# A change to a kernel

A Trainium2 kernel in raw Bass. Each change is traced through the code before it is run; then its result is given, and at the end why.

## The inputs

From the reference program:

~~~python
kernel_name = 'mk_decoder_postln_d1_seqx_r8_646e5b'
~~~

The reference program's inputs, by name, type and shape:

~~~text
x: float32 [32, 64, 128]
ctx_1024: float32 [32, 64, 128]
L0_attn_w_qkv: float32 [128, 384]
L0_attn_b_qkv: float32 [384]
L0_attn_w_out: float32 [128, 128]
L0_attn_b_out: float32 [128]
L0_xattn_Wq: float32 [128, 128]
L0_xattn_Wk: float32 [128, 128]
L0_xattn_Wv: float32 [128, 128]
L0_ffn_clip_x: float32 [1]
L0_ffn_clip_down: float32 [1]
L0_ffn_w_gate: float32 [352, 128]
L0_ffn_w_up: float32 [352, 128]
L0_ffn_w_down: float32 [128, 352]
~~~

## The kernel

This version passes the check below. Parts that the changes do not touch are left out, as marked.

~~~python
from contextlib import ExitStack
import concourse.bass as bass
from concourse import mybir
F32 = mybir.dt.float32
BF16 = mybir.dt.bfloat16
ALU = mybir.AluOpType
ACT = mybir.ActivationFunctionType
AX = mybir.AxisListType
P = 128
B, T, C = 32, 64, 128
H, HD = 16, 8
PAIRS = B // 2
GROUPS = 4
GP = PAIRS // GROUPS
GT = 2 * GP * T
STAGES = 2 * GROUPS
TILES = B * T // P
I_FF = 352
CHUNKS = [128, 128, 96]
SCALE = float(HD) ** -0.5
QMAX = 127.0
ROUND = 1.5 * 2.0 ** 23
EPS = 1e-5
TERMS = 6
PIECES = 3
ROWS = TERMS * 2 * HD
MROWS = 2 * PIECES
KW, QW = GT * 2, GT
SMAX = 8
MAX_AFTER = [(0, 1, 2), (3, 4, 5), (6, 7)] + [()] * 5
def is_self(G):
    return G < GROUPS
def side_work(G):
    work = []
    if G >= 2:
        work += [(("x1T" if is_self(G - 2) else "x2T", G - 2), 0)]
    if G >= 2 and G + 2 < STAGES:
        work += [(("q", G + 2), 1)]
    if G + 2 < STAGES:
        work += [(("v", G + 2), 1)]
    if G >= 1 and is_self(G - 1):
        work += [(("attT", G - 1), 2)]
    if G + 1 < STAGES:
        work += [(("max", G + 1), 3)]
    if G >= 1 and is_self(G - 1):
        work += [(("y", G - 1), 4)]
    if G + 3 < STAGES:
        work += [(("k", G + 3), 6)]
    if G == 0:
        work += [(("q", 3), 6)]
    if G == STAGES - 1:
        work += [(("x2T", G - 1), 8)]
    if G == 2:
        work += [(("wguT", 0), 6), (("wdT", 0), 6), (("wds", 0), 6)]
    return sorted(work, key=lambda w: w[1])
NORMS = [4] * (2 * GROUPS - 1) + [2] * 2 + [4] * 4
NORM_X2 = GROUPS
NORM_OUT = 2 * GROUPS + 1
def misc_units():
    order = []
    order.extend([("k", 0), ("q", 0), ("v", 0), ("bias", 0), ("k", 1), ("q", 1), ("max", 0), ("k", 2), ("q", 2), ("v", 1)])
    for G in range(STAGES):
        for i in range(9):
            order.extend(name for name, at in side_work(G) if at == i)
    order.extend([("x2Ta", 0), ("x2Tb", 0), ("xmaxT", 0), ("xmaxB", 0)])
    return {name: n for n, name in enumerate(order)}
def decoder_layer(nc, xT, ctxT, x_lane, w_qkv, b_qk, b_v, w_out, b_out, w_cross, clip_x, clip_down,
                  w_gate, w_up, w_down, ident, causal, ones_rows, out):
    unit = misc_units()
    with ExitStack() as ctx:
        def sb(name, shape, dt=F32):
            return ctx.enter_context(nc.sbuf_tensor(name, shape, dt))
        def ps(name, shape):
            return ctx.enter_context(nc.psum_tensor(name, shape, F32))
        def sem(name):
            return ctx.enter_context(nc.semaphore(name))
        k_dram = nc.dram_tensor("k_pieces", (STAGES, PIECES, 2, P, KW // 2), BF16, kind="Internal").ap()
        q_dram = nc.dram_tensor("q_pieces", (STAGES, PIECES, 2, P, QW // 2), BF16, kind="Internal").ap()
        m_dram = nc.dram_tensor("max_pieces", (STAGES, 2, PIECES, 32, P), BF16, kind="Internal").ap()
        XT = sb("XT", [P, GROUPS, GT])
        CT = sb("CT", [P, GROUPS, GT])
        X1T = sb("X1T", [P, GROUPS, GT])
        X0 = sb("X0", [P, 2, PAIRS // 2, C])
        X1 = sb("X1", [P, 2, PAIRS // 2, C])
        X2 = sb("X2", [P, 2, PAIRS // 2, C])
        X2T = XT[:].rearrange("p g x -> p (g x)")
        kst = [sb(f"k_stack{i}", [P, H * KW // 2], BF16) for i in range(3)]
        qst = [sb(f"q_stack{i}", [P, H * QW // 2], BF16) for i in range(3)]
        vbd = [sb(f"v_blocks{i}", [P, GP, H, 32]) for i in range(3)]
        KP = sb("k_cut", [P, PIECES, KW], BF16)
        QP = sb("q_cut", [P, PIECES, QW], BF16)
        qf, kf = sb("q_full", [P, GT]), sb("k_full", [P, GT])
        mx = sb("neg_max", [P, 64])
        MP = sb("max_split", [64, PIECES, P], BF16)
        m_rest = sb("max_rest", [64, P])
        PT = [sb(f"probs{i}", [P, GT]) for i in range(4)]
        OT = sb("att_lanes", [P, 2, 16, 32])
        rsum = sb("sum_inverse", [P, 2, 16, 2])
        ON = sb("att_norm", [P, 4, C])
        AT = sb("att_T", [P, GT])
        stats, mv = sb("stats", [P, 4, 6]), sb("mean_var", [P, 2, 4, 2])
        rstd, shift, minus_half = sb("rstd", [P, 2, 4]), sb("minus_mean_rstd", [P, 2, 4]), sb("minus_half", [P, 4])
        var_eps, neg_mean = sb("var_eps", [P, 2, 4]), sb("neg_mean", [P, 2, 4])
        Wqkv, Wout, Wx = sb("Wqkv", [P, 3 * C]), sb("Wout", [P, C]), sb("Wx", [P, 3 * C])
        bqk, bv, bo = sb("bqk", [P, 2]), sb("bv", [P, 1]), sb("bo", [P, C])
        bv_cols = sb("bv_cols", [P, P])
        idf, idb = sb("ident_f32", [P, P]), sb("ident_bf16", [P, P], BF16)
        causal_f = sb("causal_f32", [P, 2, T])
        mask_max, mask_exp = sb("mask_max", [P, GT], BF16), sb("mask_exp", [P, GT], BF16)
        clips, sig = sb("clips", [P, 2]), sb("sig", [P, 2])
        WGU, WD = sb("w_gate_up", [P, 6, C]), sb("w_down", [P, I_FF])
        wmax, wscale, winv = sb("w_max", [P, 7]), sb("w_scale", [P, 7]), sb("w_inv", [P, 7])
        WGUq, WDq = sb("w_gate_up_q", [P, 6, C], BF16), sb("w_down_q", [P, I_FF], BF16)
        WguT, WdT = sb("WguT", [P, 2 * I_FF], BF16), sb("WdT", [P, 3, C], BF16)
        diag, wd_row = sb("diag", [P, P]), sb("wd_row", [P, C])
        ones = sb("ones", [P, P])
        xmax, gmax = sb("x_absmax", [P, GROUPS + 1]), sb("abs_max", [P, 4])
        hmax = sb("h_absmax", [P, 12])
        qscale = sb("q_scale", [P, 4])
        gu_scale = sb("gu_scale", [P, 6])
        magic, spare = sb("magic", [P, 1]), sb("spare", [P, 1])
        Xq = sb("Xq", [P, TILES * P], BF16)
        act_silu = PT[0:2]
        h_all = kst[0][:].bitcast(F32).rearrange("p (t x) -> p t x", x=GT)
        h_more = kst[1][:].bitcast(F32).rearrange("p (t x) -> p t x", x=GT)
        hq = kst[2][:].rearrange("p (t x) -> p t x", x=GT)
        h_round = [qst[i][:].bitcast(F32) for i in range(2)]
        def h_of(n):
            return h_all[:, n, :] if n < 8 else h_more[:, n - 8, :]
        SM = [ps(f"scores_max{i}", [P, 512]) for i in range(2)]
        SE = [ps(f"scores_exp{i}", [P, 512]) for i in range(2)]
        OP = [ps(f"att{i}", [P, 512]) for i in range(2)]
        MI = [ps(f"misc{i}", [P, 512]) for i in range(2)]
        xt_in = [sem(f"xt_in{g}") for g in range(GROUPS)]
        ct_in = [sem(f"ct_in{g}") for g in range(GROUPS)]
        w_in, ident_in, x0_in, wx_in, bias_in, ffn_in = (
            sem(n) for n in ("w_in", "ident_in", "x0_in", "wx_in", "bias_in", "ffn_in"))
        ones_in = sem("ones_in")
        consts_set = sem("consts_set")
        masks_set = sem("masks_set")
        rows_clear = sem("rows_clear")
        bias_ready = sem("bias_ready")
        bv_ready = sem("bv_ready")
        bias_added = sem("bias_added")
        misc_ready = sem("misc_ready")
        misc_free = [sem("misc_free0"), sem("misc_free1")]
        smax_ready, smax_free = sem("smax_ready"), sem("smax_free")
        sexp_ready, exp_done, pv_done = sem("sexp_ready"), sem("exp_done"), sem("pv_done")
        att_free = sem("att_free")
        k_split, q_split = sem("k_split"), sem("q_split")
        k_stored, q_stored = sem("k_stored"), sem("q_stored")
        stack_in = [sem(f"stack_in{i}") for i in range(3)]
        mp_ready, mp_stored = sem("mp_ready"), sem("mp_stored")
        max_in = [sem(f"max_in{i}") for i in range(3)]
        on_ready = sem("on_ready")
        var_ready = sem("var_ready")
        rstd_ready = sem("rstd_ready")
        pool_step = sem("pool_step")
        normed = sem("normed")
        y_scaled, out_sum = sem("y_scaled"), sem("out_sum")
        wq_ready = sem("wq_ready")
        sig_exp = sem("sig_exp")
        gmax_ready = sem("gmax_ready")
        qscale_ready = sem("qscale_ready")
        round_done, xq_ready = sem("round_done"), sem("xq_ready")
        gate_ready, silu_done, h_done = sem("gate_ready"), sem("silu_done"), sem("h_done")
        hround_done, hq_ready = sem("hround_done"), sem("hq_ready")
        down_ready = sem("down_ready")
        stored = sem("stored")
        dve_step = sem("dve_step")
        block = ctx.enter_context(nc.Block())
        def group_tiles(x, g, us=(0, 1)):
            return [x[:, b, 2 * g + u, :] for b in range(2) for u in us]
        def norm_tiles(n):
            if n < NORM_X2:
                return group_tiles(X1, n)
            if n < NORM_X2 + GROUPS - 1:
                return group_tiles(X2, n - NORM_X2)
            if n < NORM_OUT:
                return group_tiles(X2, GROUPS - 1, (n - NORM_OUT + 2,))
            flat = X1[:].rearrange("p b u c -> p (b u) c")
            return [flat[:, 4 * (n - NORM_OUT) + i, :] for i in range(4)]
        def wait_read(engine, name):
            engine.wait_ge(misc_free[unit[name] % 2], unit[name] // 2 + 1)
        def pairs(x):
            return x[:].rearrange("p (n b t) -> p n b t", b=2, n=GP)
        def by_half(t):
            return QP[:, t, :].rearrange("p (b n t) -> p n b t", b=2, n=GP)
        def diagonal(t):
            base = KP[:, t, :]
            return bass.AP(base.tensor, base.offset, [list(base.ap[0]), [P, GP], [GP * P + T, 2], [1, T]])
        def copy_x2t(read, name, g, u0, u1):
            m = read(name)
            cols = X2T.rearrange("c (b u x) -> c b u x", b=2, x=P)[:, :, 2 * g + u0:2 * g + u1, :]
            mm = nc.scalar.activation(cols, m[:, 0:2 * P * (u1 - u0)].rearrange("c (b u x) -> c b u x", b=2, x=P), ACT.Copy)
            mm.then_inc(misc_free[unit[name] % 2], 1)
        @block.sync
        def _(sp):
            sp.dma_start(XT[:, 0], xT[:, 0]).then_inc(xt_in[0], 16)
            sp.dma_start(Wqkv[:], w_qkv).then_inc(w_in, 16)
            sp.dma_start(bqk[:], b_qk).then_inc(w_in, 16)
            sp.dma_start(idf[:], ident).then_inc(ident_in, 16)
            sp.dma_start(causal_f[:], causal).then_inc(ident_in, 16)
            def load_ones(i):
                sp.dma_start(kst[i][ROWS:P, :].rearrange("r (n x) -> r n x", x=4 * P),
                             ones_rows.bitcast(BF16).rearrange("r (n x) -> r n x", n=1).to_broadcast((P - ROWS, GP * H // 4, 4 * P))
                             ).then_inc(ones_in, 16)
            load_ones(0)
            sp.dma_start(XT[:, 1], xT[:, 1]).then_inc(xt_in[1], 16)
            def store_k(G):
                sp.wait_ge(k_split, G + 1)
                sp.dma_start(k_dram[G].rearrange("t b p x -> p (t b) x"),
                             KP[:].rearrange("p t (b x) -> p (t b) x", b=2)).then_inc(k_stored, 16)
            def store_q(G):
                sp.wait_ge(q_split, G + 1)
                sp.dma_start(q_dram[G].rearrange("t b p x -> p (t b) x"),
                             QP[:].rearrange("p t (b x) -> p (t b) x", b=2)).then_inc(q_stored, 16)
            def load_k(G):
                sp.wait_ge(k_stored, 16 * (G + 1))
                if G >= 3:
                    sp.wait_ge(sexp_ready, 8 * (G - 2))
                kd = k_dram[G].rearrange("t b (d h) x -> (t b d) (h x)", h=H)
                row = 0
                for pieces in (3, 2, 1):
                    n = pieces * 2 * HD
                    sp.dma_start(kst[G % 3][row:row + n, :], kd[0:n]).then_inc(stack_in[G % 3], 16)
                    row += n
            def load_q(G):
                sp.wait_ge(q_stored, 16 * (G + 1))
                qd = q_dram[G].rearrange("t b (d h) x -> (t b d) (h x)", h=H)
                for r, piece in enumerate((0, 0, 0, 1, 1, 2)):
                    sp.dma_start(qst[G % 3][16 * r:16 * r + 16, :],
                                 qd[16 * piece:16 * piece + 16]).then_inc(stack_in[G % 3], 16)
            def move_max(G):
                sp.wait_ge(mp_ready, G + 1)
                for b in range(2):
                    sp.dma_start(m_dram[G, b].rearrange("t r x -> r t x"),
                                 MP[32 * b:32 * b + 32]).then_inc(mp_stored, 16)
                sp.wait_ge(mp_stored, 32 * (G + 1))
                sp.dma_start(qst[G % 3][ROWS:ROWS + MROWS, :],
                             m_dram[G].rearrange("b t r x -> (b t) (r x)")).then_inc(max_in[G % 3], 16)
# ... lines 242 to 277 left out
        CONSTS = 4 + 3 + 6
# ... lines 279 to 291 left out
            def clear_rows(G):
                if G >= 3:
                    pool.wait_ge(sexp_ready, 8 * (G - 2))
                nc.gpsimd.memset(qst[G % 3][ROWS:P, :].bitcast(F32), 0.0).then_inc(rows_clear, 1)
                pool.wait_ge(rows_clear, G + 1)
# ... lines 297 to 304 left out
            def norm_factors(n):
                k, tiles = n % 2, slice(0, NORMS[n])
                pool.wait_ge(var_ready, n + 1)
                if n >= 2:
                    pool.wait_ge(normed, n - 1)
                nc.gpsimd.tensor_tensor(rstd[:, k, tiles], var_eps[:, k, tiles], minus_half[:, tiles],
                                        ALU.pow).then_inc(pool_step, 1)
                pool.wait_ge(pool_step, n + 1)
                nc.gpsimd.tensor_tensor(shift[:, k, tiles], neg_mean[:, k, tiles], rstd[:, k, tiles],
                                        ALU.mult).then_inc(rstd_ready, 1)
                pool.wait_ge(rstd_ready, n + 1)
            for G in range(STAGES):
                if 3 <= G + 1 < STAGES:
                    clear_rows(G + 1)
                if G >= 1:
                    norm_factors(G - 1)
            norm_factors(STAGES - 1)
            norm_factors(STAGES)
            x1f, x2f = (x[:].rearrange("p b u c -> p (b u) c") for x in (X1, X2))
            for n in range(4):
                pool.wait_ge(y_scaled, n + 1)
                t = x1f[:, 4 * n:4 * n + 4, :]
                nc.gpsimd.tensor_tensor(t, t, x2f[:, 4 * n:4 * n + 4, :], ALU.add).then_inc(out_sum, 1)
                norm_factors(NORM_OUT + n)
        @block.tensor
        def _(pe):
            def claim(name):
                n = unit[name]
                if n >= 2:
                    pe.wait_ge(misc_free[n % 2], n // 2)
                return MI[n % 2]
            def project_k(G):
                if G == 0:
                    pe.wait_ge(w_in, 32)
                if G == GROUPS:
                    pe.wait_ge(wx_in, 32)
                g = G % GROUPS
                w, x = (Wqkv, XT) if is_self(G) else (Wx, CT)
                pe.wait_ge((xt_in if is_self(G) else ct_in)[g], 16)
                m = claim(("k", G))
                nc.tensor.matmul(m[:], w[:, C:2 * C], x[:, g], start=True, stop=True).then_inc(misc_ready, 1)
            def project_q(G):
                g = G % GROUPS
                w, x = (Wqkv, XT) if is_self(G) else (Wx, X1T)
                m = claim(("q", G))
                if not is_self(G):
                    wait_read(pe, ("x1T", g))
                nc.tensor.matmul(m[:], w[:, 0:C], x[:, g], start=True, stop=True).then_inc(misc_ready, 1)
            def project_v(G):
                g = G % GROUPS
                w, x = (Wqkv, XT) if is_self(G) else (Wx, CT)
                m = claim(("v", G))
                for bp in range(GP):
                    mm = nc.tensor.matmul(m[:, bp * C:(bp + 1) * C], x[:, g, bp * P:(bp + 1) * P],
                                          w[:, 2 * C:3 * C], start=True, stop=True)
                mm.then_inc(misc_ready, 1)
            def bias_row():
                m = claim(("bias", 0))
                pe.wait_ge(wx_in, 32)
                pe.wait_ge(bv_ready, 1)
                nc.tensor.matmul(m[:, 0:C], bv_cols[:], Wout[:], start=True, stop=True).then_inc(misc_ready, 1)
            def scores_max(G, i):
                q, k = qst[G % 3], kst[G % 3]
                if i == 0:
                    pe.wait_ge(stack_in[G % 3], 16 * 9 * (G // 3 + 1))
                    pe.wait_ge(rows_clear, G + 1)
                if i == 0 and G < 3:
                    pe.wait_ge(ones_in, 16 * (G + 1))
                if i == 0 and G == 0:
                    pe.wait_ge(masks_set, 3)
                u, h0 = i // 4, 4 * (i % 4)
                n = SMAX * G + i
                s = SM[n % 2]
                if n >= 2:
                    pe.wait_ge(smax_free, n - 1)
                if is_self(G):
                    nc.tensor.matmul(s[:], idb[:], mask_max[:], start=True, stop=False, skip_group_check=True)
                for h in range(h0, h0 + 4):
                    for a in range(2):
                        bp = 2 * u + a
                        mm = nc.tensor.matmul(
                            s[64 * a:64 * a + 64, (h - h0) * P:(h - h0 + 1) * P],
                            q[:, h * 256 + bp * T:h * 256 + bp * T + T],
                            k[:, h * 512 + bp * P:h * 512 + bp * P + P],
                            start=not is_self(G), stop=True, skip_group_check=True)
                mm.then_inc(smax_ready, 1)
            def max_rows(G):
                m = claim(("max", G))
                pe.wait_ge(smax_free, SMAX * (G + 1))
                nc.tensor.transpose(m[0:64, 0:P], mx[:], idf[:]).then_inc(misc_ready, 1)
            def scores_exp(G, i):
                bp, h0 = i // 2, 8 * (i % 2)
                n = 8 * G + i
                s = SE[n % 2]
                q, k = qst[G % 3], kst[G % 3]
                if i == 0:
                    pe.wait_ge(max_in[G % 3], 16 * (G // 3 + 1))
                if n >= 2:
                    pe.wait_ge(exp_done, n - 1)
                if is_self(G):
                    nc.tensor.matmul(s[:], idb[:], mask_exp[:], start=True, stop=False, skip_group_check=True)
                for h in range(h0, h0 + 8):
                    mm = nc.tensor.matmul(s[:, (h - h0) * T:(h - h0 + 1) * T],
                                          k[:, h * 512 + bp * P:h * 512 + bp * P + P],
                                          q[:, h * 256 + bp * T:h * 256 + bp * T + T],
                                          start=not is_self(G), stop=True, skip_group_check=True)
                mm.then_inc(sexp_ready, 1)
            def values(G, i):
                bp, h0 = i // 2, 8 * (i % 2)
                n = 8 * G + i
                if i == 0:
                    wait_read(pe, ("v", G))
                    if G == 0:
                        pe.wait_ge(consts_set, CONSTS)
                if G >= 1:
                    if is_self(G) and i < 2:
                        pe.wait_ge(att_free, 2 * G - 1 + i)
                    if not is_self(G) and i in (0, 4):
                        pe.wait_ge(att_free, 2 * G - 1 + i // 4)
                pe.wait_ge(exp_done, n + 1)
                for h in range(h0, h0 + 8):
                    if is_self(G):
                        strip, bank, col = bp, h // 8, (h % 8) * T
                    else:
                        strip, bank, col = h // 4, bp // 2, (bp % 2) * 256 + (h % 4) * T
                    mm = nc.tensor.matmul(OP[bank][32 * strip:32 * strip + 32, col:col + T], vbd[G % 3][:, bp, h, :],
                                          PT[n % 4][:, (h - h0) * T:(h - h0 + 1) * T], start=True, stop=True,
                                          skip_group_check=True)
                mm.then_inc(pv_done, 1)
            def transposes(name, waits, tiles):
                m = claim(name)
                for s, v in waits:
                    pe.wait_ge(s, v)
                for i, t in enumerate(tiles):
                    mm = nc.tensor.transpose(m[:, i * P:(i + 1) * P], t, idf[:])
                mm.then_inc(misc_ready, 1)
            def out_projection(g):
                m = claim(("y", g))
                wait_read(pe, ("attT", g))
                for t in range(4):
                    mm = nc.tensor.matmul(m[:, t * C:(t + 1) * C],
                                          AT[:, t * P:(t + 1) * P], Wout[:], start=True, stop=True)
                mm.then_inc(misc_ready, 1)
            def ffn_weights():
                m = claim(("wguT", 0))
                pe.wait_ge(wq_ready, 3)
                mb = m[:].bitcast(BF16)
                for i, (slot, rows) in enumerate(((0, P), (1, P), (4, 96), (2, P), (3, P), (5, 96))):
                    col = (i // 3) * I_FF + (i % 3) * P
                    mm = nc.tensor.transpose(mb[:, col:col + rows], WGUq[0:rows, slot, :], idb[0:rows, 0:rows])
                mm.then_inc(misc_ready, 1)
                m = claim(("wdT", 0))
                mb = m[:].bitcast(BF16)
                for i, rows in enumerate(CHUNKS):
                    mm = nc.tensor.transpose(mb[0:rows, i * P:(i + 1) * P], WDq[:, i * P:i * P + rows], idb[:])
                mm.then_inc(misc_ready, 1)
                m = claim(("wds", 0))
                nc.tensor.matmul(m[:, 0:C], ones[:], diag[:], start=True, stop=True).then_inc(misc_ready, 1)
            def side(name, G):
                kind, g = name
                if kind == "k":
                    project_k(g)
                elif kind == "q":
                    project_q(g)
                elif kind == "v":
                    project_v(g)
                elif kind == "max":
                    max_rows(g)
                elif kind == "attT":
                    transposes(name, [(on_ready, g + 1)], [ON[:, t, :] for t in range(4)])
                elif kind == "y":
                    out_projection(g)
                elif kind == "x1T":
                    transposes(name, [(normed, g + 1)], group_tiles(X1, g))
                elif kind == "x2T":
                    transposes(name, [(normed, g + 1)], group_tiles(X2, g - GROUPS))
                elif kind == "wguT":
                    ffn_weights()
            project_k(0)
            project_q(0)
            project_v(0)
            bias_row()
            project_k(1)
            project_q(1)
            for i in range(SMAX):
                scores_max(0, i)
            pe.wait_ge(ident_in, 32)
            max_rows(0)
            project_k(2)
            project_q(2)
            project_v(1)
            for G in range(STAGES):
                for i in range(8):
                    scores_exp(G, i)
                    if i >= 1:
                        values(G, i - 1)
                    if G + 1 < STAGES:
                        for n in MAX_AFTER[i]:
                            scores_max(G + 1, n)
                    for name, at in side_work(G):
                        if at == i:
                            side(name, G)
                values(G, 7)
                for name, at in side_work(G):
                    if at == 8:
                        side(name, G)
            last = GROUPS - 1
            for u, name in enumerate(("x2Ta", "x2Tb")):
                transposes((name, 0), [(normed, STAGES + u)], group_tiles(X2, last, (u,)))
            def spread_max(m_row, m_col, source, step):
                pe.wait_ge(gmax_ready, step)
                nc.tensor.transpose(m_row, source, idf[:]).then_inc(misc_ready, 1)
                pe.wait_ge(gmax_ready, step + 1)
                nc.tensor.matmul(m_col, ones[0:1, :], gmax[0:1, 1:2] if step == 1 else gmax[0:1, 3:4],
                                 start=True, stop=True).then_inc(misc_ready, 1)
            mr, mc = claim(("xmaxT", 0)), MI[unit[("xmaxB", 0)] % 2]
            pe.wait_ge(misc_free[unit[("xmaxB", 0)] % 2], unit[("xmaxB", 0)] // 2)
            spread_max(mr[0:1, 0:P], mc[:, 0:1], gmax[:, 0:1], 1)
            for n in range(12):
                tc, ic = n // 3, n % 3
                rows = CHUNKS[ic]
                if ic == 0:
                    pe.wait_ge(xq_ready, tc + 1)
                if n == 0:
                    wait_read(pe, ("wguT", 0))
                if n >= 2:
                    pe.wait_ge(h_done, n - 1)
                for i, dst in enumerate((SM, SE)):
                    mm = nc.tensor.matmul(dst[n % 2][0:rows, :], WguT[:, i * I_FF + ic * P:i * I_FF + ic * P + rows],
                                          Xq[:, tc * 512:(tc + 1) * 512], start=True, stop=True)
                mm.then_inc(gate_ready, 1)
            spread_max(mr[0:1, P:2 * P], mc[:, 1:2], gmax[:, 2:3], 3)
            down_banks = [OP[0], OP[1], SM[0], SM[1]]
            for n in range(4):
                pe.wait_ge(hq_ready, n + 1)
                if n == 0:
                    wait_read(pe, ("wdT", 0))
                for t in range(4):
                    for ic, rows in enumerate(CHUNKS):
                        mm = nc.tensor.matmul(down_banks[n][:, t * C:(t + 1) * C],
                                              hq[0:rows, 3 * n + ic, t * P:(t + 1) * P], WdT[0:rows, ic, :],
                                              start=(ic == 0), stop=(ic == 2))
                mm.then_inc(down_ready, 1)
        @block.scalar
        def _(act):
            def read(name):
                act.wait_ge(misc_ready, unit[name] + 1)
                return MI[unit[name] % 2]
            def take_k(G):
                if G == 0:
                    act.wait_ge(w_in, 32)
                    act.wait_ge(consts_set, 1)
                if G >= 1:
                    act.wait_ge(k_split, G)
                    act.wait_ge(k_stored, 16 * G)
                bias = bqk[:, 1:2] if is_self(G) else 0.0
                m = read(("k", G))
                nc.scalar.activation(diagonal(0), pairs(m), ACT.Identity, bias=bias)
                nc.scalar.activation(kf[:], m[:], ACT.Identity, bias=bias).then_inc(misc_free[unit[("k", G)] % 2], 1)
            def take_q(G):
                if G >= 1:
                    act.wait_ge(q_split, G)
                    act.wait_ge(q_stored, 16 * G)
                bias = bqk[:, 0:1] if is_self(G) else 0.0
                m = read(("q", G))
                nc.scalar.activation(by_half(0), pairs(m), ACT.Identity, bias=bias)
                nc.scalar.activation(qf[:], m[:], ACT.Identity, bias=bias).then_inc(misc_free[unit[("q", G)] % 2], 1)
            def place_v(G):
                m = read(("v", G))
                if G == 0:
                    act.wait_ge(consts_set, CONSTS)
                if G >= 3:
                    act.wait_ge(pv_done, 8 * (G - 2))
                for b in range(2):
                    half = slice(64 * b, 64 * b + 64)
                    mm = nc.scalar.activation(
                        vbd[G % 3][half].rearrange("p n h x -> p (n h) x")[:, :, 8 * b:8 * b + 8],
                        m[half, :].rearrange("p (n d) -> p n d", d=HD), ACT.Copy)
                mm.then_inc(misc_free[unit[("v", G)] % 2], 1)
            def exps(G, i):
                n = 8 * G + i
                act.wait_ge(sexp_ready, n + 1)
                if n >= 4:
                    act.wait_ge(pv_done, n - 3)
                nc.scalar.activation(PT[n % 4][:], SE[n % 2][:], ACT.Exp, scale=SCALE).then_inc(exp_done, 1)
            def normalise(n):
                act.wait_ge(rstd_ready, n + 1)
                for t, x in enumerate(norm_tiles(n)):
                    mm = nc.scalar.activation(x, x, ACT.Identity, bias=shift[:, n % 2, t:t + 1],
                                              scale=rstd[:, n % 2, t:t + 1])
                mm.then_inc(normed, 1)
            act.dma_start(Wout[:], w_out).then_inc(wx_in, 16)
            act.dma_start(Wx[:], w_cross).then_inc(wx_in, 16)
            act.dma_start(bv[:], b_v).then_inc(bias_in, 16)
            act.dma_start(bo[:], b_out.partition_broadcast(P)).then_inc(bias_in, 16)
            take_k(0)
            take_q(0)
            place_v(0)
            take_k(1)
            take_q(1)
            take_k(2)
            take_q(2)
            place_v(1)
            for G in range(STAGES):
                for i in range(9):
                    if i < 8:
                        exps(G, i)
                    if i == 8 and G >= 1:
                        normalise(G - 1)
                    for (kind, g), at in side_work(G):
                        if at != i:
                            continue
                        if kind == "k":
                            take_k(g)
                        elif kind == "q":
                            take_q(g)
                        elif kind == "v":
                            place_v(g)
                        elif kind == "attT":
                            m = read(("attT", g))
                            for t in range(4):
                                b, u = t // 2, t % 2
                                src = m[:, b * 256:(b + 1) * 256].rearrange("c (h n q) -> c n h q", n=GP, h=2)
                                mm = nc.scalar.activation(
                                    AT[:, t * P:(t + 1) * P].rearrange("c (h q a) -> c a h q", a=2, h=2),
                                    src[:, 2 * u:2 * u + 2], ACT.Copy)
                            mm.then_inc(misc_free[unit[("attT", g)] % 2], 1)
                        elif kind == "x1T":
                            m = read(("x1T", g))
                            for b in range(2):
                                mm = nc.scalar.activation(
                                    X1T[:, g].rearrange("c (u a b t) -> c b u a t", u=2, a=2, b=2)[:, b],
                                    m[:, b * 256:(b + 1) * 256].rearrange("c (u t a) -> c u a t", u=2, a=2), ACT.Copy)
                            mm.then_inc(misc_free[unit[("x1T", g)] % 2], 1)
                        elif kind == "x2T":
                            copy_x2t(read, ("x2T", g), g - GROUPS, 0, 2)
                        elif kind == "wguT":
                            m = read(("wguT", 0))
                            mm = nc.scalar.activation(WguT[:], m[:].bitcast(BF16)[:, 0:2 * I_FF], ACT.Copy)
                            mm.then_inc(misc_free[unit[("wguT", 0)] % 2], 1)
                        elif kind == "wdT":
                            m = read(("wdT", 0))
                            mb = m[:].bitcast(BF16)
                            nc.scalar.activation(WdT[:, 0:2, :], mb[:, 0:2 * P].rearrange("p (n c) -> p n c", n=2), ACT.Copy)
                            mm = nc.scalar.activation(WdT[0:96, 2, :], mb[0:96, 2 * P:3 * P], ACT.Copy)
                            mm.then_inc(misc_free[unit[("wdT", 0)] % 2], 1)
                    if G == 3 and i == 0:
                        act.wait_ge(ffn_in, 16 * 7)
                        nc.scalar.activation(sig[:], clips[:], ACT.Exp, scale=-1.0).then_inc(sig_exp, 1)
            nc.scalar.activation(spare[:], magic[:], ACT.Silu)
            for u, name in enumerate(("x2Ta", "x2Tb")):
                normalise(STAGES - 1 + u)
                copy_x2t(read, (name, 0), GROUPS - 1, u, u + 1)
            act.wait_ge(qscale_ready, 1)
            for n in range(4):
                nc.scalar.activation(h_round[n // 2][:, (n % 2) * 512:(n % 2 + 1) * 512], X2T[:, n * 512:(n + 1) * 512],
                                     ACT.Identity, bias=magic[:], scale=qscale[:, 1:2]).then_inc(round_done, 1)
            for n in range(12):
                rows, ic = CHUNKS[n % 3], n % 3
                slot = (0, 1, 4)[ic]
                act.wait_ge(gate_ready, n + 1)
                if n >= 2:
                    act.wait_ge(h_done, n - 1)
                nc.scalar.activation(act_silu[n % 2][0:rows, :], SM[n % 2][0:rows, :], ACT.Silu,
                                     scale=gu_scale[0:rows, slot:slot + 1]).then_inc(silu_done, 1)
            act.wait_ge(qscale_ready, 2)
            for n in range(4):
                for j in range(3 * n, 3 * n + 3):
                    rows = CHUNKS[j % 3]
                    nc.scalar.activation(h_of(j)[0:rows, :], h_of(j)[0:rows, :], ACT.Identity, bias=magic[0:rows, :],
                                         scale=qscale[0:rows, 3:4]).then_inc(hround_done, 1)
            for n in range(4):
                normalise(NORM_OUT + n)
        @block.vector
        def _(dve):
            steps = [0]
            V = nc.vector
            def chained(ins):
                steps[0] += 1
                ins.then_inc(dve_step, 1)
                dve.wait_ge(dve_step, steps[0])
            def read(name):
                dve.wait_ge(misc_ready, unit[name] + 1)
                return MI[unit[name] % 2]
            def split(G, name):
                wait_read(dve, (name, G))
                full, piece = (qf, by_half) if name == "q" else (kf, diagonal)
                chained(V.tensor_tensor(pairs(full), pairs(full), piece(0), ALU.subtract))
                chained(V.tensor_copy(piece(1), pairs(full)))
                V.tensor_tensor(piece(2), pairs(full), piece(1), ALU.subtract).then_inc(q_split if name == "q" else k_split, 1)
            def reduce_max(G, first, last):
                for i in range(first, last):
                    u, h0 = i // 4, 4 * (i % 4)
                    n = SMAX * G + i
                    dve.wait_ge(smax_ready, n + 1)
                    if i == 0 and G >= 1:
                        dve.wait_ge(misc_ready, unit[("max", G - 1)] + 1)
                    dst = mx[:].rearrange("p (b h u) -> p h b u", h=H, u=2)[:, h0:h0 + 4, :, u]
                    V.tensor_reduce(dst, SM[n % 2][:].rearrange("p (h b k) -> p h b k", h=4, b=2), AX.X, ALU.max,
                                    negate=True).then_inc(smax_free, 1)
            def split_max(G):
                m = read(("max", G))
                if G >= 1:
                    dve.wait_ge(mp_stored, 32 * G)
                chained(V.tensor_copy(MP[:, 0, :], m[0:64, 0:P]))
                mm = V.tensor_tensor(m_rest[:], m[0:64, 0:P], MP[:, 0, :], ALU.subtract)
                mm.then_inc(misc_free[unit[("max", G)] % 2], 1)
                wait_read(dve, ("max", G))
                chained(V.tensor_copy(MP[:, 1, :], m_rest[:]))
                V.tensor_tensor(MP[:, 2, :], m_rest[:], MP[:, 1, :], ALU.subtract).then_inc(mp_ready, 1)
            def take_att(G, bank):
                dve.wait_ge(pv_done, 8 * G + (7 + bank if is_self(G) else 4 * (bank + 1)))
                if is_self(G):
                    src = OP[bank][:].rearrange("p (n q) -> p n q", q=32)
                else:
                    src = OP[bank][:].rearrange("p (a m q) -> p q m a", a=2, m=16)
                V.transpose(OT[:, bank], src).then_inc(att_free, 1)
                dve.wait_ge(att_free, 2 * G + bank + 1)
# ... lines 723 to 735 left out
            def moments(n):
                for t, x in enumerate(norm_tiles(n)):
                    mm = V.bn_stats(stats[:, t, :], x)
                if n >= 2:
                    dve.wait_ge(rstd_ready, n - 1)
                chained(mm)
                k, tiles = n % 2, slice(0, NORMS[n])
                for t in range(NORMS[n]):
                    mm = V.bn_aggr(mv[:, k, t, :], stats[:, t, :])
                chained(mm)
                V.tensor_scalar(neg_mean[:, k, tiles], mv[:, k, tiles, 0], -1.0, None, ALU.mult)
                V.tensor_scalar(var_eps[:, k, tiles], mv[:, k, tiles, 1], EPS, None, ALU.add).then_inc(var_ready, 1)
            def group(x, g):
                return x[:, :, 2 * g:2 * g + 2, :].rearrange("p b u c -> p b (u c)")
            def finish_self(g):
                m = read(("y", g))
                if g == 0:
                    dve.wait_ge(bias_added, 4)
                mm = V.tensor_tensor(group(X1, g), m[:].rearrange("p (b x) -> p b x", b=2), group(X0, g), ALU.add)
                mm.then_inc(misc_free[unit[("y", g)] % 2], 1)
                wait_read(dve, ("y", g))
                moments(g)
            def finish_cross(g, n, us=(0, 1)):
# ... lines 759 to 762 left out
                for b in range(2):
                    mm = V.tensor_tensor(X2[:, b, 2 * g + u0:2 * g + u1, :].rearrange("p u (q d) -> p (u q) d", d=HD),
                                         t[:, :, 8 * b:8 * b + 8],
                                         r[:, :, b:b + 1].to_broadcast((P, 16 * len(us), HD)), ALU.mult)
                chained(mm)
                x1, x2 = (x[:, :, 2 * g + u0:2 * g + u1, :].rearrange("p b u c -> p b (u c)") for x in (X1, X2))
                chained(V.tensor_tensor(x2, x2, x1, ALU.add))
                moments(n)
            def abs_max(g, n, us=(0, 1)):
                dve.wait_ge(normed, n + 1)
                x = X2[:, :, 2 * g + us[0]:2 * g + us[-1] + 1, :].rearrange("p b u c -> p b (u c)")
                return V.tensor_reduce(xmax[:, n - NORM_X2:n - NORM_X2 + 1], x, AX.XY, ALU.max, apply_absolute_value=True)
            def quantise_weights():
                dve.wait_ge(ffn_in, 16 * 7)
                parts = [(slice(0, P), slice(0, 4)), (slice(0, 96), slice(4, 6))]
                for r, s in parts:
                    V.tensor_reduce(wmax[r, s], WGU[r, s, :], AX.X, ALU.max, apply_absolute_value=True)
                chained(V.tensor_reduce(wmax[:, 6:7], WD[:], AX.X, ALU.max, apply_absolute_value=True))
                for r, s in parts + [(slice(0, P), slice(6, 7))]:
                    mm = V.tensor_scalar(wscale[r, s], wmax[r, s], 1.0 / QMAX, None, ALU.mult)
# ... lines 783 to 786 left out
                for slot in range(6):
                    r = slice(0, P) if slot < 4 else slice(0, 96)
                    mm = V.tensor_scalar(WGU[r, slot, :], WGU[r, slot, :], winv[r, slot:slot + 1], ROUND, ALU.mult, ALU.add)
                mm = V.tensor_scalar(WD[:], WD[:], winv[:, 6:7], ROUND, ALU.mult, ALU.add)
                chained(mm)
                for w in [WGU[r, s, :] for r, s in parts] + [WD[:]]:
                    mm = V.tensor_scalar(w, w, ROUND + QMAX, ROUND - QMAX - 1, ALU.min, ALU.max)
                chained(mm)
                for q, w in [(WGUq[r, s, :], WGU[r, s, :]) for r, s in parts]:
# ... lines 796 to 798 left out
            def clamp(dst, src, src_ready, first, done, every):
                for n in range(len(dst) + 1):
                    if n < len(dst):
                        dve.wait_ge(src_ready, first + n + 1)
                        steps[0] += 1
                        V.tensor_scalar(dst[n], src[n], ROUND + QMAX, ROUND, ALU.min, ALU.subtract).then_inc(dve_step, 1)
                    if n >= 1:
                        dve.wait_ge(dve_step, steps[0] - (n < len(dst)))
                        mm = V.tensor_scalar(dst[n - 1], dst[n - 1], -QMAX - 1, None, ALU.max)
                        if n % every == 0:
                            mm.then_inc(done, 1)
# ... lines 810 to 827 left out
            for G in range(STAGES):
# ... lines 829 to 845 left out
                if G >= 1:
                    if is_self(G - 1):
                        finish_self(G - 1)
                    else:
                        finish_cross(G - 1 - GROUPS, G - 1)
                if G + 3 < STAGES:
# ... lines 852 to 870 left out
            chained(abs_max(GROUPS - 1, STAGES, (1,)))
            V.tensor_reduce(gmax[:, 0:1], xmax[:], AX.X, ALU.max).then_inc(gmax_ready, 1)
            m_row = read(("xmaxT", 0))
            V.tensor_reduce(gmax[0:1, 1:2], m_row[0:1, 0:P], AX.X, ALU.max).then_inc(gmax_ready, 1)
            m_col = read(("xmaxB", 0))
            chained(V.tensor_scalar(qscale[:, 0:1], m_col[:, 0:1], sig[:, 0:1], 1.0 / QMAX, ALU.mult, ALU.mult))
# ... lines 877 to 883 left out
            for n in range(13):
# ... lines 885 to 889 left out
                if n >= 1:
                    rows = CHUNKS[(n - 1) % 3]
                    dve.wait_ge(h_done, n)
                    mm = V.tensor_reduce(hmax[0:rows, n - 1:n], h_of(n - 1)[0:rows, :], AX.X, ALU.max,
                                         apply_absolute_value=True)
            chained(mm)
            V.tensor_reduce(gmax[:, 2:3], hmax[:], AX.X, ALU.max).then_inc(gmax_ready, 1)
            dve.wait_ge(misc_ready, len(unit) + 1)
            V.tensor_reduce(gmax[0:1, 3:4], m_row[0:1, P:2 * P], AX.X, ALU.max).then_inc(gmax_ready, 1)
            dve.wait_ge(misc_ready, len(unit) + 2)
            chained(V.tensor_scalar(qscale[:, 2:3], m_col[:, 1:2], sig[:, 1:2], 1.0 / QMAX, ALU.mult, ALU.mult))
            V.reciprocal(qscale[:, 3:4], qscale[:, 2:3]).then_inc(qscale_ready, 1)
# ... lines 902 to 904 left out
            def quantise_h(n):
                units = range(3 * n, 3 * n + 3)
                clamp([hq[0:CHUNKS[j % 3], j, :] for j in units], [h_of(j)[0:CHUNKS[j % 3], :] for j in units],
                      hround_done, 3 * n, hq_ready, 3)
            def scale_y(n):
                dve.wait_ge(down_ready, n + 1)
                V.tensor_tensor(x1f[:, 4 * n:4 * n + 4, :], down_banks[n][:].rearrange("p (n c) -> p n c", c=C),
                                wd_row[:].rearrange("p (n c) -> p n c", n=1).to_broadcast((P, 4, C)),
                                ALU.mult).then_inc(y_scaled, 1)
            def out_moments(n):
                dve.wait_ge(out_sum, n + 1)
                moments(NORM_OUT + n)
# ... lines 917 to 928 left out
def kernel(x, ctx_1024, L0_attn_w_qkv, L0_attn_b_qkv, L0_attn_w_out, L0_attn_b_out, L0_xattn_Wq, L0_xattn_Wk,
# ... lines 930 to 933 left out
    def by_group(a):
        a = np.asarray(a).reshape(2, GROUPS, GP, T, C)
        return a.transpose(4, 1, 2, 0, 3).reshape(C, GROUPS, GT)
    def by_channel(w):
        return np.asarray(w).reshape(C, H, HD).transpose(0, 2, 1).reshape(C, C)
    x_lane = np.asarray(x).reshape(TILES, 2, T, C).transpose(2, 1, 0, 3).reshape(P, TILES, C)
    wqkv = [np.asarray(L0_attn_w_qkv)[:, i * C:(i + 1) * C] for i in range(3)]
# ... lines 941 to 959 left out
    args = [nc.dram_tensor(n, a.shape, mybir.dt.from_np(a.dtype), kind="ExternalInput").ap() for n, a in arrays.items()]
    args.append(nc.dram_tensor("out_lane", (P, TILES, C), F32, kind="ExternalOutput").ap())
    decoder_layer(nc, *args)
    got = np.asarray(run(nc, [arrays], core_ids=[0]).results[0]["out_lane"])
    return got.reshape(T, 2, TILES, C).transpose(2, 1, 0, 3).reshape(B, T, C)
~~~

## The check

Each version is built for the chip and then run in the instruction-level simulator with its race detector on. The run must end, and the outputs must be finite and agree with the reference within bounds. A version can fail by a data race, a semaphore race, a deadlock, NaN or inf, wrong values, a read of memory that it has not written, or a refusal by the build. The simulator fills memory that was never written with NaN and refuses most reads of bytes that still belong to an earlier tile. The race detector takes semaphore waits and drains, with what follows from them, as order. Queue order serves between TensorE's matmuls and transposes, except in the row-tile case below; on another engine it does not order a compute instruction's write after an earlier compute instruction's read, whatever the distance. It also counts as data races, when nothing orders them, two engines on one PSUM bank and 32-partition quadrant, reads included; two matmuls from different row tiles of one tiling mode into one bank and quadrant; and two Pool instructions in which different Q7 cores both read or both write the same 16 partitions, the cores being counted from each operand's start partition. A wait on an engine's compute instruction covers its earlier compute instructions. Most reads of SBUF or PSUM bytes last written under another tensor's name are refused, padding included.

## Change 1, to the kernel above

~~~diff
--- before.py
+++ after.py
@@ -27,7 +27,11 @@
 MROWS = 2 * PIECES
 KW, QW = GT * 2, GT
 SMAX = 8
-MAX_AFTER = [(0, 1, 2), (3, 4, 5), (6, 7)] + [()] * 5
+def max_units(G, i):
+    if G + 1 == STAGES:
+        return ()
+    table = [(0, 1, 2, 3), (4, 5), (6, 7)] if G == 0 else [(), (0, 1), (2, 3), (4, 5), (6, 7)]
+    return table[i] if i < len(table) else ()
 def is_self(G):
     return G < GROUPS
 def side_work(G):
@@ -41,7 +45,7 @@
     if G >= 1 and is_self(G - 1):
         work += [(("attT", G - 1), 2)]
     if G + 1 < STAGES:
-        work += [(("max", G + 1), 3)]
+        work += [(("max", G + 1), 2 if G == 0 else 3)]
     if G >= 1 and is_self(G - 1):
         work += [(("y", G - 1), 4)]
     if G + 3 < STAGES:
@@ -495,12 +499,11 @@
             project_v(1)
             for G in range(STAGES):
                 for i in range(8):
+                    for n in max_units(G, i):
+                        scores_max(G + 1, n)
                     scores_exp(G, i)
                     if i >= 1:
                         values(G, i - 1)
-                    if G + 1 < STAGES:
-                        for n in MAX_AFTER[i]:
-                            scores_max(G + 1, n)
                     for name, at in side_work(G):
                         if at == i:
                             side(name, G)
~~~

### Trace

1. The diff, hunk by hunk.
- Hunk 1: `MAX_AFTER` is replaced by `max_units(G, i)`. It sets at which `i` TensorE issues `scores_max(G + 1, n)`. It touches banks `SM[0]`, `SM[1]`, semaphores `smax_ready`, `smax_free`, `stack_in`, `rows_clear`, `ones_in`.
- Hunk 2: `side_work` places `("max", G + 1)` at 2 for `G == 0` and at 3 otherwise. It touches `misc_units`, the `MI` banks, `misc_ready`, and the place of `max_rows`.
- Hunk 3: in the TensorE loop, `scores_max` moves from behind `scores_exp`/`values` to in front of `scores_exp` at the same `i`.

2. Does the new position of "max" renumber the `MI` units? `misc_units` appends names by `i` from 0 to 8. For `G = 0` the list is `("v", 2)` at 1, `("max", 1)` at 2, then `("k", 3)` and `("q", 3)` at 6. Before the change, max stood at 3, with nothing else at 2 or 3. The order is v2, max1, k3, q3 in both versions. The initial ten names take units 0 to 9, so v2 is 10, max1 is 11, k3 is 12 and q3 is 13, as before. For `G >= 1` the position stays 3. Bank parity and the thresholds of `misc_free` do not move, which closes the question.

3. Is a removed guard missing? The old loop had `if G + 1 < STAGES`. The new function has `if G + 1 == STAGES: return ()`. With `G` from 0 to 7, both skip only `G = 7`. For `i` of 5 to 7 the new function returns `()`. Each stage 1 to 7 still gets its eight units, in order 0 to 7. Closed.

4. `G = 0` on TensorE. At `i = 0` it issues `scores_max(1, 0..3)`, n = 8 to 11, before `scores_exp(0, 0)`. Unit 8 waits for `stack_in[1]` at 144, `rows_clear` at 2, `ones_in` at 32, and `smax_free` at 7. Unit 11 waits for `smax_free` at 10, that is, for the reductions of units 8 and 9.
The printed `reduce_max(1, ...)` needs `smax_ready` at n + 1 and, at unit 0, `misc_ready` at `unit[("max", 0)] + 1` = 7. TensorE has already issued `max_rows(0)` before the loop. Could the vector queue sit behind a `pv_done` wait here? The lines 829 to 845 that order its stage loop are left out, so no claim is made from them. Nothing printed closes a cycle in this first trip.

5. The rest of `G = 0`. At `i = 1` come units 12 and 13. At `i = 2` come units 14 and 15, and only then the side work. `max_rows(1)` runs at `i = 2` and waits:
`pe.wait_ge(smax_free, SMAX * (G + 1))`, which is 16. All sixteen units, 0 to 15, are already in the TensorE queue. The count can be reached, so stage 0 is consistent with its new position 2.

6. Do the moved matmuls endanger a bank or stack? `scores_max` writes `SM[n % 2]` and keeps `pe.wait_ge(smax_free, n - 1)`, which covers the reduction of unit n - 2, the last reader of that bank. `scores_exp` uses `SE`, a different pair of tensors, with its own `exp_done` wait. The stack of stage G + 1 is guarded inside `scores_max` at `i == 0` by `stack_in` and `rows_clear`. Those waits moved with the call. No race opens there.

7. A middle trip, `G = 1`. Its table is `[(), (0, 1), (2, 3), (4, 5), (6, 7)]`. For stage 2, n = 16 + unit:
- `i = 0`: none.
- `i = 1`: n = 16, 17.
- `i = 2`: n = 18, 19.
- `i = 3`: n = 20, 21, then `scores_exp(1, 3)`, `values(1, 2)`, then the side work at 3.
- `i = 4`: n = 22, 23.
The side work at 3 contains `("max", 2)`, from `2 if G == 0 else 3`. Does `max_rows(2)` find all its reductions possible?

8. `max_rows(2)` executes `pe.wait_ge(smax_free, SMAX * (G + 1))` with `G = 2`, so it waits for 24. The only printed increment of `smax_free` is in `reduce_max`, one per unit, after `dve.wait_ge(smax_ready, n + 1)`. `smax_ready` rises by one per `scores_max`. After n = 21 it is 22 at most, so the reduction of unit 22 waits for 23 and cannot start. `smax_free` therefore stops at 22 at most.
TensorE stands at its wait for 24. Units 22 and 23, which alone could supply the missing two, are issued at `i = 4`, behind that wait in the same instruction stream. The Trainium skill on PSUM and TensorE describes matmuls as starting and completing in program order, with only weight loads pulled ahead, so they cannot pass the wait.

9. Could a left-out line supply the two counts? The reduction of a stage is done by `reduce_max` on `SM`, and each call waits for its own `smax_ready`. The hidden vector lines choose only where the calls stand, and any order of them meets the same missing matmuls. The cycle is TensorE on `smax_free` 24, VectorE on `smax_ready` 23, TensorE again.

10. The last trips. `G = 6` has the same table and position 3, so it would wait for 64 with 62 reachable. `G = 7` has no max work. Stages 1 to 6 all carry the mismatch, and `G = 1` meets it first.

11. Weighing. The unit numbering, the guards, the `SM` waits and stage 0 hold on the printed lines. The certain fault is at `G = 1, i = 3`: the transpose of `mx` is queued before the last two score units it waits for. It does not depend on timing. No printed line points to a race ahead of it. The forecast is a run that stops in stage 1 with TensorE and VectorE waiting on each other.

Verdict before the run: it deadlocks (chance of passing: 2 in 100).

### Result

The version deadlocked.

~~~text
DeadlockException: Deadlock detected!
simulate(): machine quiescent with 44 timeline(s) still parked — deadlock:
  core 0 I-145: parked on SemWait { wait: SyncWait { sync_type: semaphore, id: 137, ant_name: Some("mp_ready"), wait_mode: sem_ge_imm, wait_value: Some(3), wait_reg: None }, receive_overhead_ns: 0 }
  core 0 I-2646: parked on SemWait { wait: SyncWait { sync_type: semaphore, id: 126, ant_name: Some("sexp_ready"), wait_mode: sem_ge_imm, wait_value: Some(13), wait_reg: None }, receive_overhead_ns: 4 }
  core 0 I-284: parked on SemWait { wait: SyncWait { sync_type: semaphore, id: 143, ant_name: Some("var_ready"), wait_mode: sem_ge_imm, wait_value: Some(1), wait_reg: None }, receive_overhead_ns: 35 }
  core 0 I-3150: parked on SemWait { wait: SyncWait { sync_type: semaphore, id: 124, ant_name: Some("smax_ready"), wait_mode: sem_ge_imm, wait_value: Some(23), wait_reg: None }, receive_overhead_ns: 7 }
  core 0 I-894: parked on SemWait { wait: SyncWait { sync_type: semaphore, id: 125, ant_name: Some("smax_free"), wait_mode: sem_ge_imm, wait_value: Some(24), wait_reg: None }, receive_overhead_ns: 29 }
[cut]
~~~

## Trying a fix

Step 8 found it: `smax_free` 24 is `max_rows(2)`, `smax_ready` 23 is the reduction of unit 22, and the other three printed waits follow (the list is cut). A repair must queue "max" behind units 6 and 7, at 4 for `G >= 1`; stage 0's 2 already fits.

~~~diff
--- before.py
+++ after.py
@@ -46,5 +46,5 @@
         work += [(("attT", G - 1), 2)]
     if G + 1 < STAGES:
-        work += [(("max", G + 1), 2 if G == 0 else 3)]
+        work += [(("max", G + 1), 2 if G == 0 else 4)]
     if G >= 1 and is_self(G - 1):
         work += [(("y", G - 1), 4)]
~~~

At `i = 4` units 6 and 7 are issued before the side work, so all eight reductions can precede the transpose. The sort is stable and "max" is appended before "y", so unit numbers and bank parities stay. The main risk is the left-out vector order: a later stage might reduce more units before `take_att` than the new table has issued. Stage 1 passed its `on_ready` wait at `i = 2`, which makes that unlikely. Chance of passing: 88 in 100.

The patched version passed the check.

The run confirms that all stages end with max at 4, and that the left-out vector order, at which the forecast guessed, fits; it was not run on a chip. The patch cures the fault and keeps the new spread, giving up one iteration between `max_rows` and the next stage. That a repair must queue max at 4 is too strong: a table ending at `i = 3` would also put units 6 and 7 first.

## Why change 1 failed

A wait in an in-order queue can be met only by work that does not stand behind it in that queue. The rule comes from the code's wait and from the Trainium skill's page "TensorE: Matmul & The Clock Gate", by which matmuls start and complete in program order. Before the change, `MAX_AFTER` issued all eight units by `i = 2`, ahead of max at 3. A chip would hang as well (not run).

The trace in hindsight. Step 8 decided it, with step 7's table, and the deadlock bore out both.

Recounted: units 10 to 13 for v2, max1, k3 and q3; 144, 2, 32 and 7 for unit 8's waits; 10 for unit 11; 62 against 64 at `G = 6`.

Step 4 left open the order of the vector lines that are left out. The failing run got through stage 0 and into stage 1, so that order makes no cycle there. Step 9 did not need that order. Step 10's later stages were not reached in the failing run, but the arithmetic holds. The patched version, with the same `max_units`, supports steps 3 and 6 in the simulator.

To carry over. When producer units, or a wait that depends on them, are moved in an in-order queue, compare the count that each such wait on that queue needs with the units issued before it, also where another engine raises the semaphore, separately for every branch of the schedule, including where side work stands within the same iteration.
